# Clean-up of the gather-and-sum stage: unused helpers and the start-up fills with their semaphore targets

A Trainium2 kernel in raw Bass, reviewed for correctness before it was run.

## The reference

~~~python
import numpy as np
import jax
import jax.numpy as jnp
def _softmax(x, axis=-1):
    return jax.nn.softmax(x, axis=axis)
def _gelu(x):
    return jax.nn.gelu(x, approximate=True)
def _silu(x):
    return jax.nn.silu(x)
def _sigmoid(x):
    return jax.nn.sigmoid(x)
def _layernorm(x, axis=-1, eps=1e-05):
    m = jnp.mean(x, axis=axis, keepdims=True)
    v = jnp.var(x, axis=axis, keepdims=True)
    return (x - m) / jnp.sqrt(v + eps)
def _scatter_add(tgt, idx, src, axis=0):
    return tgt.at[idx].add(src)
def _segment_sum(src, seg, n):
    return jax.ops.segment_sum(src, seg, n)
kernel_name = 'mk_gnn_resnorm_d4_gnn_r8_5413b1'
def setup_inputs(seed: int=0):
    np.random.seed(seed)
    _w = jnp.asarray
    def _rec_inputs():
        import jax
        import jax.numpy as jnp
        _gk = jax.random.key(seed)
        x = -0.000202 + 1 * jax.random.normal(jax.random.fold_in(_gk, 1), (12500, 64), jnp.float32)
        _s = jax.random.randint(jax.random.fold_in(_gk, 2), (100000,), 0, 12500, jnp.int32)
        _d = jax.random.randint(jax.random.fold_in(_gk, 3), (100000,), 0, 12500, jnp.int32)
        _loop = jnp.arange(12500, dtype=jnp.int32)
        src = jnp.concatenate([_s, _d, _loop])
        dst = jnp.concatenate([_d, _s, _loop])
        _o = jnp.argsort(dst, stable=True)
        src = src[_o]
        dst = dst[_o]
        edge_attr_64 = 5.93493e-05 + 1.00006 * jax.random.normal(jax.random.fold_in(_gk, 13), (212500, 64), jnp.float32)
        node_vec = 0.0014194 + 1.00024 * jax.random.normal(jax.random.fold_in(_gk, 15), (12500,), jnp.float32)
        return (x, src, dst, edge_attr_64, node_vec)
    x, src, dst, edge_attr_64, node_vec = _rec_inputs()
    def _L0_gnn_setup():
        import jax, jax.numpy as jnp
        import numpy as np
        N_NODES = 12500
        N_EDGES = 150000
        D_NODE = 64
        D_EDGE = 64
        HIDDEN = 128
        EPS = 1e-05
        def _layer_norm(h, g, b):
            mu = jnp.mean(h, axis=-1, keepdims=True)
            var = jnp.mean(jnp.square(h - mu), axis=-1, keepdims=True)
            return (h - mu) * jax.lax.rsqrt(var + EPS) * g + b
        key = jax.random.key(seed)
        ks = jax.random.split(key, 10)
        d_in = D_NODE + D_EDGE
        s0 = 1.0 / np.sqrt(d_in)
        s1 = 1.0 / np.sqrt(HIDDEN)
        return {'x': jax.random.normal(ks[0], (N_NODES, D_NODE), dtype=jnp.float32), 'edge_index': jax.random.randint(ks[1], (2, N_EDGES), 0, N_NODES, dtype=jnp.int64), 'edge_attr': jax.random.normal(ks[2], (N_EDGES, D_EDGE), dtype=jnp.float32), 'W0': jax.random.uniform(ks[3], (d_in, HIDDEN), jnp.float32, -s0, s0), 'b0': jnp.zeros((HIDDEN,), jnp.float32), 'W1': jax.random.uniform(ks[4], (HIDDEN, HIDDEN), jnp.float32, -s1, s1), 'b1': jnp.zeros((HIDDEN,), jnp.float32), 'W2': jax.random.uniform(ks[5], (HIDDEN, D_NODE), jnp.float32, -s1, s1), 'b2': jnp.zeros((D_NODE,), jnp.float32), 'ln_g': jnp.ones((D_NODE,), jnp.float32), 'ln_b': jnp.zeros((D_NODE,), jnp.float32)}
    _L0_gnn_all = _L0_gnn_setup()
    _L0_gnn_in = {k: v for k, v in _L0_gnn_all.items() if k in ('W0', 'b0', 'W1', 'b1', 'W2', 'b2', 'ln_g', 'ln_b')}
    del _L0_gnn_all
    def _L1_gnn_setup():
        import jax, jax.numpy as jnp
        import numpy as np
        N, E, F_IN, HID, OUT = (12500, 125000, 64, 64, 64)
        def _sage_conv(h, src, dst, W_l, b_l, W_r):
            n = h.shape[0]
            summed = jax.ops.segment_sum(h[src], dst, num_segments=n)
            cnt = jax.ops.segment_sum(jnp.ones_like(dst, dtype=h.dtype), dst, num_segments=n)
            agg = summed / jnp.maximum(cnt, 1.0)[:, None]
            return agg @ W_l.T + b_l + h @ W_r.T
        key = jax.random.key(seed)
        ks = jax.random.split(key, 8)
        s = 1.0 / np.sqrt(F_IN)
        return {'x': jax.random.normal(ks[0], (N, F_IN), dtype=jnp.float32), 'edge_index': jax.random.randint(ks[1], (2, E), 0, N, dtype=jnp.int64), 'W1_l': jax.random.normal(ks[2], (HID, F_IN), dtype=jnp.float32) * s, 'b1_l': jnp.zeros((HID,), dtype=jnp.float32), 'W1_r': jax.random.normal(ks[3], (HID, F_IN), dtype=jnp.float32) * s, 'W2_l': jax.random.normal(ks[4], (OUT, HID), dtype=jnp.float32) * s, 'b2_l': jnp.zeros((OUT,), dtype=jnp.float32), 'W2_r': jax.random.normal(ks[5], (OUT, HID), dtype=jnp.float32) * s}
    _L1_gnn_all = _L1_gnn_setup()
    _L1_gnn_in = {k: v for k, v in _L1_gnn_all.items() if k in ('W1_l', 'b1_l', 'W1_r', 'W2_l', 'b2_l', 'W2_r')}
    del _L1_gnn_all
    def _L2_gnn_setup():
        import jax, jax.numpy as jnp
        import numpy as np
        N, E, D, ED, G = (12500, 200000, 64, 64, 512)
        LN_EPS = 1e-05
        def _gine_conv(x, src, dst, edge_attr, We, be, Wm, bm, eps):
            ea = jax.nn.silu(edge_attr @ We + be)
            msg = jax.nn.silu(jnp.maximum(x[src] + ea, 0.0) @ Wm + bm)
            agg = jax.ops.segment_sum(msg, dst, num_segments=x.shape[0])
            return agg + (1.0 + eps) * x
        def _graph_norm(x, g, gamma, beta):
            f = x.shape[1]
            cnt = jax.ops.segment_sum(jnp.ones((x.shape[0],), x.dtype), g, num_segments=G) * f
            cnt = jnp.maximum(cnt, 1.0)
            mean = jax.ops.segment_sum(x.sum(-1), g, num_segments=G) / cnt
            var = jax.ops.segment_sum((x * x).sum(-1), g, num_segments=G) / cnt - mean ** 2
            xn = (x - mean[g][:, None]) / jnp.sqrt(var + LN_EPS)[g][:, None]
            return xn * gamma + beta
        key = jax.random.key(seed)
        ks = jax.random.split(key, 16)
        s_e = 1.0 / np.sqrt(ED)
        s_n = 1.0 / np.sqrt(D)
        inp = {'x': jax.random.normal(ks[0], (N, D), jnp.float32), 'edge_index': jax.random.randint(ks[1], (2, E), 0, N, dtype=jnp.int32), 'edge_attr': jax.random.normal(ks[2], (E, ED), jnp.float32), 'node2graph': jnp.sort(jax.random.randint(ks[3], (N,), 0, G, dtype=jnp.int32)), 'We1': jax.random.normal(ks[4], (ED, D), jnp.float32) * s_e, 'be1': jnp.zeros((D,), jnp.float32), 'Wm1': jax.random.normal(ks[5], (D, D), jnp.float32) * s_n, 'bm1': jnp.zeros((D,), jnp.float32), 'eps1': jnp.array([0.1], jnp.float32), 'gamma1': jnp.ones((D,), jnp.float32), 'beta1': jnp.zeros((D,), jnp.float32), 'We2': jax.random.normal(ks[6], (ED, D), jnp.float32) * s_e, 'be2': jnp.zeros((D,), jnp.float32), 'Wm2': jax.random.normal(ks[7], (D, D), jnp.float32) * s_n, 'bm2': jnp.zeros((D,), jnp.float32), 'eps2': jnp.array([0.1], jnp.float32), 'gamma2': jnp.ones((D,), jnp.float32), 'beta2': jnp.zeros((D,), jnp.float32)}
        return inp
    _L2_gnn_all = _L2_gnn_setup()
    _L2_gnn_in = {k: v for k, v in _L2_gnn_all.items() if k in ('We1', 'be1', 'Wm1', 'bm1', 'eps1', 'gamma1', 'beta1', 'We2', 'be2', 'Wm2', 'bm2', 'eps2', 'gamma2', 'beta2')}
    del _L2_gnn_all
    def _L3_gnn_setup():
        import jax, jax.numpy as jnp
        import numpy as np
        N, E, D, H = (6250, 100000, 64, 4)
        key = jax.random.key(seed)
        ks = jax.random.split(key, 10)
        scale = 1.0 / np.sqrt(D)
        return {'node_embeddings': jax.random.normal(ks[0], (N, D), jnp.float32), 'node_sign_influence': jax.random.normal(ks[1], (N,), jnp.float32), 'src': jax.random.randint(ks[2], (E,), 0, N, jnp.int32), 'tgt': jax.random.randint(ks[3], (E,), 0, N, jnp.int32), 'Wq': jax.random.normal(ks[4], (D, H * D), jnp.float32) * scale, 'bq': jnp.zeros((H * D,), jnp.float32), 'Wk': jax.random.normal(ks[5], (D, H * D), jnp.float32) * scale, 'bk': jnp.zeros((H * D,), jnp.float32), 'Wv': jax.random.normal(ks[6], (D, H * D), jnp.float32) * scale, 'bv': jnp.zeros((H * D,), jnp.float32), 'Wo': jax.random.normal(ks[7], (H * D, D), jnp.float32) * (1.0 / np.sqrt(H * D)), 'bo': jnp.zeros((D,), jnp.float32)}
    _L3_gnn_all = _L3_gnn_setup()
    _L3_gnn_in = {k: v for k, v in _L3_gnn_all.items() if k in ('Wq', 'bq', 'Wk', 'bk', 'Wv', 'bv', 'Wo', 'bo')}
    del _L3_gnn_all
    return {'x': x, 'src': src, 'dst': dst, 'edge_attr_64': edge_attr_64, 'node_vec': node_vec, 'L0_gnn_W0': _L0_gnn_in['W0'], 'L0_gnn_b0': _L0_gnn_in['b0'], 'L0_gnn_W1': _L0_gnn_in['W1'], 'L0_gnn_b1': _L0_gnn_in['b1'], 'L0_gnn_W2': _L0_gnn_in['W2'], 'L0_gnn_b2': _L0_gnn_in['b2'], 'L0_gnn_ln_g': _L0_gnn_in['ln_g'], 'L0_gnn_ln_b': _L0_gnn_in['ln_b'], 'L1_gnn_W1_l': _L1_gnn_in['W1_l'], 'L1_gnn_b1_l': _L1_gnn_in['b1_l'], 'L1_gnn_W1_r': _L1_gnn_in['W1_r'], 'L1_gnn_W2_l': _L1_gnn_in['W2_l'], 'L1_gnn_b2_l': _L1_gnn_in['b2_l'], 'L1_gnn_W2_r': _L1_gnn_in['W2_r'], 'L2_gnn_We1': _L2_gnn_in['We1'], 'L2_gnn_be1': _L2_gnn_in['be1'], 'L2_gnn_Wm1': _L2_gnn_in['Wm1'], 'L2_gnn_bm1': _L2_gnn_in['bm1'], 'L2_gnn_eps1': _L2_gnn_in['eps1'], 'L2_gnn_gamma1': _L2_gnn_in['gamma1'], 'L2_gnn_beta1': _L2_gnn_in['beta1'], 'L2_gnn_We2': _L2_gnn_in['We2'], 'L2_gnn_be2': _L2_gnn_in['be2'], 'L2_gnn_Wm2': _L2_gnn_in['Wm2'], 'L2_gnn_bm2': _L2_gnn_in['bm2'], 'L2_gnn_eps2': _L2_gnn_in['eps2'], 'L2_gnn_gamma2': _L2_gnn_in['gamma2'], 'L2_gnn_beta2': _L2_gnn_in['beta2'], 'L3_gnn_Wq': _L3_gnn_in['Wq'], 'L3_gnn_bq': _L3_gnn_in['bq'], 'L3_gnn_Wk': _L3_gnn_in['Wk'], 'L3_gnn_bk': _L3_gnn_in['bk'], 'L3_gnn_Wv': _L3_gnn_in['Wv'], 'L3_gnn_bv': _L3_gnn_in['bv'], 'L3_gnn_Wo': _L3_gnn_in['Wo'], 'L3_gnn_bo': _L3_gnn_in['bo']}
def reference(x, src, dst, edge_attr_64, node_vec, L0_gnn_W0, L0_gnn_b0, L0_gnn_W1, L0_gnn_b1, L0_gnn_W2, L0_gnn_b2, L0_gnn_ln_g, L0_gnn_ln_b, L1_gnn_W1_l, L1_gnn_b1_l, L1_gnn_W1_r, L1_gnn_W2_l, L1_gnn_b2_l, L1_gnn_W2_r, L2_gnn_We1, L2_gnn_be1, L2_gnn_Wm1, L2_gnn_bm1, L2_gnn_eps1, L2_gnn_gamma1, L2_gnn_beta1, L2_gnn_We2, L2_gnn_be2, L2_gnn_Wm2, L2_gnn_bm2, L2_gnn_eps2, L2_gnn_gamma2, L2_gnn_beta2, L3_gnn_Wq, L3_gnn_bq, L3_gnn_Wk, L3_gnn_bk, L3_gnn_Wv, L3_gnn_bv, L3_gnn_Wo, L3_gnn_bo):
    import jax
    import jax.numpy as jnp
    def _L0_gnn_ref(x, edge_index, edge_attr, W0, b0, W1, b1, W2, b2, ln_g, ln_b):
        import jax, jax.numpy as jnp
        import numpy as np
        N_NODES = 12500
        N_EDGES = 150000
        D_NODE = 64
        D_EDGE = 64
        HIDDEN = 128
        EPS = 1e-05
        def _layer_norm(h, g, b):
            mu = jnp.mean(h, axis=-1, keepdims=True)
            var = jnp.mean(jnp.square(h - mu), axis=-1, keepdims=True)
            return (h - mu) * jax.lax.rsqrt(var + EPS) * g + b
        col = edge_index[1]
        agg = jax.ops.segment_sum(edge_attr, col, num_segments=N_NODES)
        h = jnp.concatenate([x, agg], axis=-1)
        h = jax.nn.relu(h @ W0 + b0)
        h = jax.nn.relu(h @ W1 + b1)
        h = h @ W2 + b2
        h = _layer_norm(h, ln_g, ln_b)
        return h + x
    def _L1_gnn_ref(x, edge_index, W1_l, b1_l, W1_r, W2_l, b2_l, W2_r):
        import jax, jax.numpy as jnp
        import numpy as np
        N, E, F_IN, HID, OUT = (12500, 125000, 64, 64, 64)
        def _sage_conv(h, src, dst, W_l, b_l, W_r):
            n = h.shape[0]
            summed = jax.ops.segment_sum(h[src], dst, num_segments=n)
            cnt = jax.ops.segment_sum(jnp.ones_like(dst, dtype=h.dtype), dst, num_segments=n)
            agg = summed / jnp.maximum(cnt, 1.0)[:, None]
            return agg @ W_l.T + b_l + h @ W_r.T
        src, dst = (edge_index[0], edge_index[1])
        h = jax.nn.relu(_sage_conv(x, src, dst, W1_l, b1_l, W1_r))
        return _sage_conv(h, src, dst, W2_l, b2_l, W2_r)
    def _L2_gnn_ref(x, edge_index, edge_attr, node2graph, We1, be1, Wm1, bm1, eps1, gamma1, beta1, We2, be2, Wm2, bm2, eps2, gamma2, beta2):
        import jax, jax.numpy as jnp
        import numpy as np
        N, E, D, ED, G = (12500, 200000, 64, 64, 512)
        LN_EPS = 1e-05
        def _gine_conv(x, src, dst, edge_attr, We, be, Wm, bm, eps):
            ea = jax.nn.silu(edge_attr @ We + be)
            msg = jax.nn.silu(jnp.maximum(x[src] + ea, 0.0) @ Wm + bm)
            agg = jax.ops.segment_sum(msg, dst, num_segments=x.shape[0])
            return agg + (1.0 + eps) * x
        def _graph_norm(x, g, gamma, beta):
            f = x.shape[1]
            cnt = jax.ops.segment_sum(jnp.ones((x.shape[0],), x.dtype), g, num_segments=G) * f
            cnt = jnp.maximum(cnt, 1.0)
            mean = jax.ops.segment_sum(x.sum(-1), g, num_segments=G) / cnt
            var = jax.ops.segment_sum((x * x).sum(-1), g, num_segments=G) / cnt - mean ** 2
            xn = (x - mean[g][:, None]) / jnp.sqrt(var + LN_EPS)[g][:, None]
            return xn * gamma + beta
        src, dst = (edge_index[0], edge_index[1])
        identity = x
        out = _gine_conv(x, src, dst, edge_attr, We1, be1, Wm1, bm1, eps1)
        out = _graph_norm(out, node2graph, gamma1, beta1)
        out = jnp.maximum(out, 0.0)
        out = _gine_conv(x, src, dst, edge_attr, We2, be2, Wm2, bm2, eps2)
        out = _graph_norm(out, node2graph, gamma2, beta2)
        out = out + identity
        return jnp.maximum(out, 0.0)
    def _L3_gnn_ref(node_embeddings, node_sign_influence, src, tgt, Wq, bq, Wk, bk, Wv, bv, Wo, bo):
        import jax, jax.numpy as jnp
        import numpy as np
        N, D = node_embeddings.shape
        H = Wq.shape[1] // D
        sqrt_d = np.float32(np.sqrt(D))
        Q = (node_embeddings @ Wq + bq).reshape(N, H, D)
        K = (node_embeddings @ Wk + bk).reshape(N, H, D)
        V = (node_embeddings @ Wv + bv).reshape(N, H, D)
        scores = jnp.einsum('ehd,ehd->eh', Q[src], K[tgt]) / sqrt_d
        scores = scores * node_sign_influence[src][:, None]
        m = jax.ops.segment_max(scores, src, num_segments=N)
        ex = jnp.exp(scores - m[src])
        s = jax.ops.segment_sum(ex, src, num_segments=N)
        attn = ex / (s[src] + 1e-10)
        out = jax.ops.segment_sum(V[tgt] * attn[:, :, None], src, num_segments=N)
        return out.reshape(N, H * D) @ Wo + bo
    edge_index = jnp.stack([src, dst])
    batch0 = jnp.zeros((12500,), jnp.int32)
    x = _layernorm(x + _L0_gnn_ref(x, edge_index, edge_attr_64, L0_gnn_W0, L0_gnn_b0, L0_gnn_W1, L0_gnn_b1, L0_gnn_W2, L0_gnn_b2, L0_gnn_ln_g, L0_gnn_ln_b), axis=-1)
    x = _layernorm(x + _L1_gnn_ref(x, edge_index, L1_gnn_W1_l, L1_gnn_b1_l, L1_gnn_W1_r, L1_gnn_W2_l, L1_gnn_b2_l, L1_gnn_W2_r), axis=-1)
    x = _layernorm(x + _L2_gnn_ref(x, edge_index, edge_attr_64, batch0, L2_gnn_We1, L2_gnn_be1, L2_gnn_Wm1, L2_gnn_bm1, L2_gnn_eps1, L2_gnn_gamma1, L2_gnn_beta1, L2_gnn_We2, L2_gnn_be2, L2_gnn_Wm2, L2_gnn_bm2, L2_gnn_eps2, L2_gnn_gamma2, L2_gnn_beta2), axis=-1)
    x = _layernorm(x + _L3_gnn_ref(x, node_vec, src, dst, L3_gnn_Wq, L3_gnn_bq, L3_gnn_Wk, L3_gnn_bk, L3_gnn_Wv, L3_gnn_bv, L3_gnn_Wo, L3_gnn_bo), axis=-1)
    return x
_drawn_inputs = setup_inputs
def setup_inputs(seed=0):
    import zlib
    import numpy as np
    out = dict(_drawn_inputs(seed))
    spreads = {'L0_gnn_b0': (0.0, 0.387),
     'L0_gnn_b1': (0.0, 0.1),
     'L0_gnn_b2': (0.0, 0.1),
     'L0_gnn_ln_g': (1.0, 0.2),
     'L0_gnn_ln_b': (0.0, 0.1),
     'L1_gnn_b1_l': (0.0, 0.1),
     'L1_gnn_b2_l': (0.0, 0.1),
     'L2_gnn_be1': (0.0, 0.1),
     'L2_gnn_bm1': (0.0, 0.1),
     'L2_gnn_gamma1': (1.0, 0.2),
     'L2_gnn_beta1': (0.0, 0.1),
     'L2_gnn_be2': (0.0, 0.342),
     'L2_gnn_bm2': (0.0, 0.1),
     'L2_gnn_gamma2': (1.0, 0.2),
     'L2_gnn_beta2': (0.0, 0.1),
     'L3_gnn_bq': (0.0, 0.537),
     'L3_gnn_bk': (0.0, 0.8),
     'L3_gnn_bv': (0.0, 0.1),
     'L3_gnn_bo': (0.0, 0.1)}
    factors = {}
    for name, (base, spread) in spreads.items():
        noise = np.random.default_rng([zlib.crc32(name.encode()), seed]).standard_normal(out[name].shape)
        drawn = base * np.exp(spread * noise) if base else spread * noise
        out[name] = jnp.asarray(drawn.astype(out[name].dtype))
    for name, factor in factors.items():
        out[name] = (out[name] * factor).astype(out[name].dtype)
    return out
~~~

## The kernel before

This version passed the check below.

Parts that the change does not touch are left out, as marked.

~~~python
from contextlib import ExitStack
import concourse.bass as bass
from concourse import mybir
F32 = mybir.dt.float32
BF16 = mybir.dt.bfloat16
I32 = mybir.dt.int32
ALU = mybir.AluOpType
ACT = mybir.ActivationFunctionType
AX = mybir.AxisListType
P = 128
N = 12500
D = 64
E = 212500
NT = -(-N // P)
NPAD = NT * P
TILES = -(-E // (P * 8)) * 8
LASTROW = E - (P - 1) * TILES
LO = 16
class List:
    def __init__(self, name, shift, fields):
        self.name, self.shift, self.width = name, shift, 1 << shift
        self.buckets = (NPAD >> shift) + 1
        self.hi = -(-self.buckets // LO)
        self.bins = self.hi * LO
        self.chunks = -(-(TILES + self.buckets) // 16) * 16
        self.jt = -(-self.chunks // P)
        self.fields = fields
BY_DST = List("dst", 7, 4)
BY_SRC = List("src", 5, 2)
LISTS = (BY_DST, BY_SRC)
J = 8
NG = 7
NGROUPS = NT // NG
LN_EPS = 1e-5
HEADS = 4
NO_SCORE = -1e30
NO_MAX = -1e29
ABSENT = 4096
class Count:
    def __init__(self, sem, start=0):
        self.sem, self.start, self.n = sem, start, 0
    def inc(self, ins):
        ins.then_inc(self.sem, 1)
        self.n += 1
    def wait(self, eng):
        eng.wait_ge(self.sem, self.start + self.n)
def bcast(ap, shape):
    return ap.broadcast_to(shape)
def sort_edges(nc, src, dst, tables, chunk_bucket, l_hist):
    with ExitStack() as ctx:
        def sb(name, shape, dt):
            return ctx.enter_context(nc.sbuf_tensor("sort_" + name, shape, dt))
        def ps(name, shape, dt=F32):
            return ctx.enter_context(nc.psum_tensor("sort_" + name, shape, dt))
        def sem(name):
            return ctx.enter_context(nc.semaphore("sort_" + name))
        node = {"dst": sb("dst", [P, TILES], I32), "src": sb("src", [P, TILES], I32)}
        other = {"dst": node["src"], "src": node["dst"]}
        bucket = {l.name: sb(l.name + "_bucket", [P, TILES], F32) for l in LISTS}
        row = {l.name: sb(l.name + "_row", [P, TILES, l.fields], I32) for l in LISTS}
        tmp = sb("tmp", [P, TILES], I32)
        HG = TILES // 16
        parts = {l.name: (sb(l.name + "_hi", [P, TILES], BF16), sb(l.name + "_lo", [P, TILES], BF16)) for l in LISTS}
        hot = {l.name: (sb(l.name + "_hothi", [P, HG, l.hi], BF16), sb(l.name + "_hotlo", [P, HG, LO], BF16)) for l in LISTS}
        iota_i = sb("iota_i", [P, 512], I32)
        iota_b = sb("iota_b", [P, 32], BF16)
        iota_f = sb("iota_f", [P, 512], F32)
        rowj = sb("rowj", [P, 32], F32)
        rowj_i = sb("rowj_i", [P, 32], I32)
        before = sb("before", [P, P], BF16)
        notbefore = sb("notbefore", [P, P], BF16)
        ones_row = sb("ones_row", [1, P], F32)
        hist = {l.name: ps(l.name + "_hist", [l.hi, LO]) for l in LISTS}
        hist_sb = {l.name: sb(l.name + "_histsb", [l.hi, LO], F32) for l in LISTS}
        line = {l.name: sb(l.name + "_line", [1, 6, l.bins], F32) for l in LISTS}
        line_i = {l.name: sb(l.name + "_linei", [1, l.bins], I32) for l in LISTS}
        rank = {l.name: ps(l.name + "_rank", [P, l.bins]) for l in LISTS}
        ends_ps = {l.name: ps(l.name + "_endsps", [P, l.bins]) for l in LISTS}
# ... lines 79 to 81 left out
        G = 8
        onehot = {l.name: sb(l.name + "_onehot", [P, 2, G, l.bins], BF16) for l in LISTS}
        prod = {l.name: sb(l.name + "_prod", [P, l.bins], F32) for l in LISTS}
        slot = {l.name: sb(l.name + "_slot", [P, G], F32) for l in LISTS}
# ... lines 86 to 108 left out
        TABLE_STEPS = sum(2 + l.jt for l in LISTS) + 2
        CONSTS = 8
        LINE_STEPS = 8 * len(LISTS)
        SLOT_STEPS = 5 * len(LISTS)
        with nc.Block() as block:
# ... lines 114 to 132 left out
            def _(dve):
# ... lines 134 to 140 left out
                p.inc(dve.memset(row["dst"][:, :, 3:4], 0))
                p.inc(dve.tensor_scalar(row["dst"][:, :, 2:3], tmp[:].unsqueeze(2), E - 1, None, ALU.min))
                dve.wait_ge(loaded, 64)
                p.wait(dve)
                for l in LISTS:
                    key, oth, w = node[l.name], other[l.name], row[l.name]
                    p.inc(dve.tensor_scalar(w[:, :, 0:1], oth[:].unsqueeze(2), N - 1, None, ALU.min))
                    p.inc(dve.tensor_scalar(w[:, :, 1:2], key[:].unsqueeze(2), l.width - 1, None, ALU.bitwise_and))
                    p.inc(dve.tensor_scalar(tmp[:], key[:], l.shift, None, ALU.logical_shift_right))
                    p.wait(dve)
                    p.inc(dve.tensor_copy(bucket[l.name][:], tmp[:]))
                    p.wait(dve)
                    p.inc(dve.tensor_scalar(tmp[:], tmp[:], LO - 1, None, ALU.bitwise_and))
                    p.wait(dve)
                    p.inc(dve.tensor_copy(parts[l.name][1][:], tmp[:]))
                    p.wait(dve)
                    p.inc(dve.tensor_scalar(tmp[:], key[:], l.shift + 4, None, ALU.logical_shift_right))
                    p.wait(dve)
                    p.inc(dve.tensor_copy(parts[l.name][0][:], tmp[:]))
                    p.wait(dve)
                def count_onehots(i):
                    for l in LISTS:
                        for part, width, hot_part in ((parts[l.name][0], l.hi, hot[l.name][0]), (parts[l.name][1], LO, hot[l.name][1])):
                            dve.tensor_tensor(hot_part[:], part[:, bass.ds(i * HG, HG)].unsqueeze(2).broadcast_to([P, HG, width]),
                                              iota_b[:, 0:width].unsqueeze(1).broadcast_to([P, HG, width]), ALU.is_equal).then_inc(hot_ready, 1)
                count_onehots(0)
                with dve.Fori(1, 16) as i:
# ... lines 168 to 174 left out
                for l in LISTS:
                    ln = line[l.name]
                    p.inc(dve.tensor_copy(line_i[l.name][:], ln[:, 0, :]))
                    p.wait(dve)
                    p.inc(dve.tensor_scalar(line_i[l.name][:], line_i[l.name][:], P - 1, None, ALU.add))
                    p.wait(dve)
                    p.inc(dve.tensor_scalar(line_i[l.name][:], line_i[l.name][:], 7, None, ALU.logical_shift_right))
                    p.wait(dve)
                    p.inc(dve.tensor_copy(ln[:, 1, :], line_i[l.name][:]))
# ... lines 184 to 188 left out
                    p.wait(dve)
                    p.inc(dve.tensor_scalar(ln[:, 3, :], ln[:, 3, :], float(P), None, ALU.mult))
                dve.wait_ge(ends_done, 2)
                q = Count(table_ready)
                for l in LISTS:
                    q.inc(dve.tensor_copy(ends[l.name][:], ends_ps[l.name][:]))
                    q.wait(dve)
                    for j in range(l.jt):
                        q.inc(dve.tensor_scalar(prod[l.name][:], ends[l.name][:], rowj[:, j:j + 1], 0.0, ALU.is_le, ALU.add, accum_out=of_chunk[l.name][:, j:j + 1]))
                        q.wait(dve)
                    q.inc(dve.tensor_scalar(of_chunk_i[l.name][:], of_chunk[l.name][:], float(l.buckets - 1), None, ALU.min))
                empty_v = empty[:].rearrange("p (c f) -> p c f", f=2)
                q.inc(dve.memset(empty[:], 0))
# ... lines 202 to 204 left out
                def rank_onehots(i, k):
                    for l in LISTS:
                        dve.tensor_tensor(onehot[l.name][:, k], bucket[l.name][:, bass.ds(i * G, G)].unsqueeze(2).broadcast_to([P, G, l.bins]),
                                          iota_f[:, 0:l.bins].unsqueeze(1).broadcast_to([P, G, l.bins]), ALU.is_equal).then_inc(onehot_ready, 1)
                def rank_group(i, k):
                    steps = Count(slot_step, i * SLOT_STEPS)
                    for t in range(G):
                        for l in LISTS:
                            dve.wait_ge(rank_ready[l.name], i * G + t + 1)
                            dve.tensor_tensor_reduce(prod[l.name][:], onehot[l.name][:, k, t, :], rank[l.name][:], 1.0, 0.0, ALU.mult, ALU.add,
                                                     slot[l.name][:, t:t + 1]).then_inc(rank_read[l.name], 1)
                    for l in LISTS:
# ... lines 217 to 219 left out
                        steps.wait(dve)
                        steps.inc(dve.tensor_scalar(si[:, 1, :], si[:, 0, :], P - 1, None, ALU.bitwise_and))
                        steps.inc(dve.tensor_scalar(si[:, 2, :], si[:, 0, :], 7, None, ALU.logical_shift_right))
                        steps.wait(dve)
                        steps.inc(dve.scalar_tensor_tensor(at[l.name][k][:], si[:, 1, :], float(l.chunks), si[:, 2, :], ALU.mult, ALU.add))
# ... lines 225 to 227 left out
                GROUPS = TILES // G
# ... lines 229 to 248 left out
            def _(pe):
                def count_tile(t, first):
                    for l in LISTS:
                        h, w = hot[l.name]
                        pe.matmul(hist[l.name][:], h[:, t, :], w[:, t, :], start=first, stop=False, skip_group_check=True).then_inc(hot_used, 1)
                def count_rest():
                    with pe.Fori(1, HG) as t:
                        for l in LISTS:
                            h, w = hot[l.name]
                            pe.matmul(hist[l.name][:], h[:, bass.ds(t, 1), :].squeeze(1), w[:, bass.ds(t, 1), :].squeeze(1), start=False, stop=False, skip_group_check=True).then_inc(hot_used, 1)
                pe.wait_ge(hot_ready, 4)
                count_tile(0, True)
                count_rest()
                with pe.Fori(1, 16) as i:
                    pe.wait_ge(hot_ready, i * 4 + 4)
                    count_tile(0, False)
                    count_rest()
                pe.wait_ge(consts, CONSTS)
# ... lines 267 to 269 left out
                for l in LISTS:
                    pe.matmul(rank[l.name][:], ones_row[:], line[l.name][:, 3, :], start=True, stop=False, skip_group_check=True)
                def rank_group(i, k, first=False):
                    pe.wait_ge(onehot_ready, i * 2 + 2)
                    for t in range(G):
                        for l in LISTS:
                            hot_t = onehot[l.name][:, k, t, :]
                            pe.matmul(rank[l.name][:], before[:], hot_t, start=False, stop=False, skip_group_check=True).then_inc(rank_ready[l.name], 1)
                        for l in LISTS:
                            hot_t = onehot[l.name][:, k, t, :]
                            pe.wait_ge(rank_read[l.name], i * G + t + 1)
                            pe.matmul(rank[l.name][:], notbefore[:], hot_t, start=False, stop=False, skip_group_check=True).then_inc(tile_summed, 1)
                with pe.Fori(0, TILES // G, 2) as i:
                    rank_group(i, 0)
# ... lines 284 to 297 left out
            def _(pool):
                pool.wait_ge(filled, 64)
                def scatter_group(i, k):
                    pool.wait_ge(slot_step, i * SLOT_STEPS + SLOT_STEPS)
                    pool.nop(nofuse=True)
                    for t in range(G):
                        for l in LISTS:
                            pool.indirect_dma_start(tables[l.name], bass.IndirectOffsetOnAxis(ap=at[l.name][k][:, t:t + 1], axis=0),
                                                    stage[l.name][k][:, t, :], None).then_inc(scattered[k], 16)
                with pool.Fori(0, TILES // G, 2) as i:
                    scatter_group(i, 0)
# ... lines 309 to 311 left out
WEIGHTS = [
# ... lines 313 to 321 left out
ROWS = ("L0_gnn_b2", "L0_gnn_ln_g", "L0_gnn_ln_b", "L1_gnn_b1_l", "L1_gnn_b2_l", "L2_gnn_gamma2", "L2_gnn_beta2", "L3_gnn_bo")
def load_shared(nc, keep, by_dst, a, tables, chunk_bucket):
    s = {}
    def sb(name, shape, dt=F32, stack=keep):
        s[name] = stack.enter_context(nc.sbuf_tensor(name, shape, dt))
    with ExitStack() as ctx:
        loaded = ctx.enter_context(nc.semaphore("shared_loaded"))
        cleared = ctx.enter_context(nc.semaphore("shared_cleared"))
        made = ctx.enter_context(nc.semaphore("shared_made"))
        transposed = ctx.enter_context(nc.semaphore("shared_transposed"))
# ... lines 332 to 358 left out
        table = ctx.enter_context(nc.sbuf_tensor("shared_table", [P, BY_DST.chunks, BY_DST.fields], I32))
        iota_i = ctx.enter_context(nc.sbuf_tensor("shared_iota", [P, P], I32))
        raw = ctx.enter_context(nc.sbuf_tensor("shared_raw", [D, 4, D], F32))
        flip = [ctx.enter_context(nc.psum_tensor(f"shared_flip{i}", [D, 512], F32)) for i in range(4)]
        flip_k = ctx.enter_context(nc.psum_tensor("shared_flipk", [D, 512], F32))
        last = N - (NT - 1) * P
        n_loads = 2 + 2 + 5 + 4 + 4 + 1 + len(ROWS) + 6 + 1 + 2
        with nc.Block() as block:
            @block.sync
            def _(sp):
# ... lines 369 to 383 left out
                for i, w in enumerate(("L1_gnn_W1_l", "L1_gnn_W1_r", "L1_gnn_W2_l", "L1_gnn_W2_r")):
                    load(raw[:, i, :], a[w])
                load(s["eps"][:], a["L2_gnn_eps2"].unsqueeze(0).broadcast_to([P, 1]))
                for i, w in enumerate(ROWS):
                    load(s["rows"][:, i, :], a[w].unsqueeze(0).broadcast_to([P, D]))
                for w in "qkv":
                    load(s["W" + w][0:D, :], a["L3_gnn_W" + w])
# ... lines 391 to 412 left out
            def _(dve):
# ... lines 414 to 427 left out
                dve.wait_ge(cleared, 11 + HEADS)
    return s
def gather_sum(nc, name, s, rows, index, counted, edge=None, ea=None):
    width = D + 1 if counted else D
    groups = BY_DST.chunks // J
    with ExitStack() as ctx:
        def sb(n, shape, dt=F32):
            return [ctx.enter_context(nc.sbuf_tensor(f"{name}_{n}{k}", shape, dt)) for k in range(2)]
        def ps(n, shape):
            return [ctx.enter_context(nc.psum_tensor(f"{name}_{n}{k}", shape, F32)) for k in range(2)]
        def sem(n):
            return ctx.enter_context(nc.semaphore(f"{name}_{n}"))
        idx = sb("idx", [P, J], I32)
        got = sb("got", [P, J, width])
        onehot = sb("onehot", [P, J, P])
        banks = 2 if counted else 1
        per_bank = J // banks
        total = ps("total", [P, banks, 512])
        idx_copied = sem("idx_copied")
        gathered = [sem(f"gathered{k}") for k in range(2)]
        onehot_ready = sem("onehot_ready")
        summed = sem("summed")
        added = sem("added")
        started = sem("started")
        if edge:
            flipped = ps("flipped", [D, 512])
            turned = sb("turned", [D + 1, J, P])
            product = ps("product", [P, J, D])
            made = sb("made", [P, J, D])
            flip_ready = sem("flip_ready")
            flip_used = sem("flip_used")
            product_ready = sem("product_ready")
            made_ready = sem("made_ready")
            ea_moved = [sem(f"ea_moved{k}") for k in range(2)]
        if edge == "message":
            attr = sb("attr", [P, J, D])
        def per_group(run):
            def go(eng):
                run(0, 0, True)
                run(1, 1, True)
                with eng.Fori(2, groups - 1, 2) as g:
                    run(g, 0, False)
                    run(g + 1, 1, False)
            return go
        def uses(g, k):
            return (g - k) // 2 + 1 if isinstance(g, int) else None
        def dma_count(g, k, n):
            return (g - k) * (8 * n) + 16 * n
        with nc.Block() as block:
            @block.gpsimd
            def _(pool):
                def group(g, k, first):
                    if not first:
                        pool.wait_ge(summed, g - 1)
                    pool.tensor_copy(idx[k][:], index[:, bass.ds(g * J, J)]).then_inc(idx_copied, 1)
                    pool.wait_ge(idx_copied, g + 1)
                    pool.nop(nofuse=True)
                    for t in range(J):
                        pool.indirect_dma_start(got[k][:, t, 0:D], None, rows, bass.IndirectOffsetOnAxis(ap=idx[k][:, t:t + 1], axis=0)).then_inc(gathered[k], 16)
                per_group(group)(pool)
            @block.tensor
            def _(pe):
                pe.wait_ge(started, 2 + 2 * counted + 2 * bool(edge))
                def group(g, k, first):
                    pe.wait_ge(gathered[k], dma_count(g, k, J))
                    if edge == "message":
                        pe.wait_ge(ea_moved[k], dma_count(g, k, 1))
                    if edge:
                        for h in range(2):
                            if not (first and k == 0):
                                pe.wait_ge(flip_used, 2 * g - 1 + h)
                            for t in range(4 * h, 4 * h + 4):
                                to = flipped[h][:, (t - 4 * h) * P:(t - 4 * h + 1) * P]
                                ins = pe.matmul(to, got[k][:, t, 0:D], s["ident"][:], start=True, stop=edge == "attr")
                                if edge == "message":
                                    ins = pe.matmul(to, attr[k][:, t, :], s["ident"][:], start=False, stop=True)
                            ins.then_inc(flip_ready, 1)
                        if not first:
                            pe.wait_ge(made_ready, g - 1)
                        for h in range(2):
                            pe.wait_ge(flip_used, 2 * g + 1 + h)
                            for t in range(4 * h, 4 * h + 4):
                                ins = pe.matmul(product[k][:, t, :], turned[k][:, t, :], s["We" if edge == "attr" else "Wm"][:], start=True, stop=True)
                        ins.then_inc(product_ready, 1)
                    pe.wait_ge(onehot_ready, g + 1)
                    if not first:
                        pe.wait_ge(added, J * (g - 1))
                    if edge == "message":
                        pe.wait_ge(made_ready, g + 1)
                    for t in range(J):
                        what = made[k][:, t, :] if edge == "message" else got[k][:, t, :]
                        at = (t % per_bank) * width
                        ins = pe.matmul(total[k][:, t // per_bank, at:at + width], onehot[k][:, t, :], what, start=True, stop=True)
                    ins.then_inc(summed, 1)
                per_group(group)(pe)
            @block.vector
            def _(dve):
                dve.memset(s["acc"][:], 0.0).then_inc(started, 1)
                dve.memset(idx[0][:], 0).then_inc(started, 1) if False else dve.memset(onehot[0][:], 0.0).then_inc(started, 1)
                if counted:
                    for k in range(2):
                        dve.memset(got[k][:, :, D:D + 1], 1.0).then_inc(started, 1)
                if edge:
                    for k in range(2):
                        dve.memset(turned[k][D:D + 1, :, :], 1.0).then_inc(started, 1)
                dve.wait_ge(started, 2 + 2 * counted + 2 * bool(edge))
                def compare(g, k):
                    dve.tensor_tensor(onehot[k][:], s["dst_local"][:, bass.ds(g * J, J)].unsqueeze(2).broadcast_to([P, J, P]),
                                      s["iota_row"][:].unsqueeze(1).broadcast_to([P, J, P]), ALU.is_equal).then_inc(onehot_ready, 1)
                def add(g, k):
                    buckets = [dve.value_load(s["dst_bucket"][0:1, bass.ds(g * J + t, 1)], min_val=0, max_val=BY_DST.buckets - 1) for t in range(J)]
                    dve.wait_ge(summed, g + 1)
                    for t in range(J):
                        if not (isinstance(g, int) and g == 0 and t == 0):
                            dve.wait_ge(added, g * J + t)
                        at = (t % per_bank) * width
                        to = s["acc"][:, bass.ds(buckets[t], 1), 0:width].squeeze(1)
                        dve.tensor_tensor(to, to, total[k][:, t // per_bank, at:at + width], ALU.add).then_inc(added, 1)
                def group(g, k, first):
                    if not first:
                        dve.wait_ge(summed, g - 1)
                    compare(g, k)
                    add(g, k)
                per_group(group)(dve)
            if edge:
                @block.scalar
                def _(act):
                    act.wait_ge(started, 2 + 2 * counted + 2)
                    def group(g, k, first):
                        for h in range(2):
                            act.wait_ge(flip_ready, 2 * g + 1 + h)
                            if not first and h == 0:
                                act.wait_ge(product_ready, g - 1)
                            act.activation(turned[k][0:D, 4 * h:4 * h + 4, :].rearrange("d t p -> d (t p)"), flipped[h][:],
                                           ACT.Copy if edge == "attr" else ACT.Relu).then_inc(flip_used, 1)
                        act.wait_ge(product_ready, g + 1)
                        if not first:
                            if edge == "attr":
                                act.wait_ge(ea_moved[k], dma_count(g - 2, k, 1))
                            else:
                                act.wait_ge(summed, g - 1)
                        act.activation(made[k][:], product[k][:], ACT.Silu).then_inc(made_ready, 1)
                    per_group(group)(act)
                @block.sync
                def _(sp):
                    def group(g, k, first):
                        there = ea[:, bass.ds(g * J, J), :]
                        if edge == "attr":
                            sp.wait_ge(made_ready, g + 1)
                            sp.dma_start(there, made[k][:]).then_inc(ea_moved[k], 16)
                        else:
                            if not first:
                                sp.wait_ge(flip_used, 2 * g - 2)
                            sp.dma_start(attr[k][:], there).then_inc(ea_moved[k], 16)
                    per_group(group)(sp)
                    if edge == "attr":
                        for k in range(2):
                            sp.wait_ge(ea_moved[k], groups // 2 * 16)
def row(s, name, n):
    return s["rows"][:, ROWS.index(name), :].unsqueeze(1).broadcast_to([P, n, D])
class Roots:
    def __init__(self, ctx, nc, name):
        self.asked = ctx.enter_context(nc.semaphore(name + "_var_ready"))
        self.given = ctx.enter_context(nc.semaphore(name + "_root_ready"))
NORM_STEPS = 6
def layer_norm(dve, c, v, sq, stat, out, roots, n_root):
# ... lines 594 to 596 left out
    c.wait(dve)
    c.inc(dve.tensor_scalar(stat[:, 1, :], stat[:, 0, :], 1.0 / D, None, ALU.mult))
    c.wait(dve)
    c.inc(dve.tensor_tensor(v, v, stat[:, 1, :].unsqueeze(2).broadcast_to([P, n, D]), ALU.subtract))
    c.wait(dve)
    c.inc(dve.tensor_tensor(sq, v, v, ALU.mult))
# ... lines 603 to 606 left out
    c.wait(dve)
    c.inc(dve.tensor_tensor(out, v, stat[:, 3, :].unsqueeze(2).broadcast_to([P, n, D]), ALU.mult))
def norm_root(act, s, stat, roots, n_root):
    act.wait_ge(roots.asked, n_root + 1)
    act.activation(stat[:, 3, :], stat[:, 2, :], ACT.Sqrt, bias=s["ln_eps"][:, 0:1], scale=1.0 / D).then_inc(roots.given, 1)
def nodes(nc, name, s, kind, rows_out, H=None):
    SPLIT = ((0, 4), (4, NG))
    hidden = 2 if kind == "mlp" else 0
    with ExitStack() as ctx:
        def sb(n, shape, dt=F32):
            return ctx.enter_context(nc.sbuf_tensor(f"{name}_{n}", shape, dt))
        def ps(n, shape):
            return ctx.enter_context(nc.psum_tensor(f"{name}_{n}", shape, F32))
        def sem(n):
            return ctx.enter_context(nc.semaphore(f"{name}_{n}"))
# ... lines 622 to 640 left out
        elif kind == "sage1":
            STEPS, JOIN, weights = 6, 4, ()
        else:
            STEPS, JOIN, weights = 6 + NORM_STEPS, 4, ()
        with nc.Block() as block:
            @block.vector
            def _(dve):
                with dve.Fori(0, NGROUPS) as i:
                    c = Count(step, i * STEPS)
                    tiles = bass.ds(i * NG, NG)
                    if kind == "mlp":
                        c.inc(dve.tensor_copy(joined[:, :, 0:D], s["X"][:, tiles, :]))
                        c.inc(dve.tensor_copy(joined[:, :, D:], s["acc"][:, tiles, 0:D]))
                    else:
                        c.inc(dve.tensor_scalar(count[:], s["acc"][:, tiles, D:D + 1].squeeze(2), 1.0, None, ALU.max))
                        c.wait(dve)
                        c.inc(dve.reciprocal(count[:], count[:]))
                        c.wait(dve)
                        c.inc(dve.tensor_tensor(joined[:, :, 0:D], s["acc"][:, tiles, 0:D], count[:].unsqueeze(2).broadcast_to([P, NG, D]), ALU.mult))
                        c.inc(dve.tensor_copy(joined[:, :, D:], (s["X"] if kind == "sage1" else H)[:, tiles, :]))
                    dve.wait_ge(y_ready, i + 1)
                    if kind == "mlp":
# ... lines 663 to 671 left out
                    elif kind == "sage1":
                        c.inc(dve.tensor_tensor(v[:], y_ps[:], row(s, "L1_gnn_b1_l", NG), ALU.add))
                        c.wait(dve)
                        c.inc(dve.tensor_scalar(H[:, tiles, :], v[:], 0.0, None, ALU.max))
                    else:
                        c.inc(dve.tensor_tensor(v[:], y_ps[:], row(s, "L1_gnn_b2_l", NG), ALU.add))
                        c.wait(dve)
# ... lines 679 to 700 left out
            def _(act):
                with act.Fori(0, NGROUPS) as i:
                    for n in range(1 + hidden):
                        act.wait_ge(dense_ready, i * (1 + hidden) + n + 1)
                        frm = dense[n - 1] if n else flipped
                        for b, (t0, t1) in enumerate(SPLIT):
                            to = act_in[n][:, t0:t1, :].rearrange("k t p -> k (t p)")
                            if n:
                                ins = act.activation(to, frm[:, b, 0:(t1 - t0) * P], ACT.Relu, bias=s["b0" if n == 1 else "b1"][:, 0:1])
                            else:
                                ins = act.activation(to, frm[:, b, 0:(t1 - t0) * P], ACT.Copy)
                            ins.then_inc(act_ready, 1)
# ... lines 713 to 715 left out
            def _(sp):
                with sp.Fori(0, NGROUPS) as i:
                    sp.wait_ge(step, i * STEPS + STEPS)
                    sp.dma_start(rows_out.rearrange("(t p) f -> p t f", p=P)[:, bass.ds(i * NG, NG), :],
                                 (H if kind == "sage1" else s["X"])[:, bass.ds(i * NG, NG), :]).then_inc(stored, 16)
                sp.wait_ge(stored, NGROUPS * 16)
def graph_norm(nc, s, o, rows_out):
    with ExitStack() as ctx:
        def sb(n, shape, dt=F32):
            return ctx.enter_context(nc.sbuf_tensor(f"norm_{n}", shape, dt))
        def sem(n):
            return ctx.enter_context(nc.semaphore(f"norm_{n}"))
# ... lines 728 to 732 left out
        tot = ctx.enter_context(nc.psum_tensor("norm_tot", [P, 2], F32))
# ... lines 734 to 737 left out
        STEPS = 12 + NORM_STEPS
# ... lines 739 to 742 left out
        with nc.Block() as block:
# ... lines 744 to 757 left out
            def _(dve):
                c = Count(step)
                X, acc = s["X"], s["acc"][:, 0:NT, 0:D]
                c.inc(dve.tensor_scalar(st[:, 0:1], s["eps"][:], 1.0, None, ALU.add))
                c.wait(dve)
                c.inc(dve.scalar_tensor_tensor(o[:], X[:], st[:, 0:1], acc, ALU.mult, ALU.add))
                dve.wait_ge(masked, 1)
                c.wait(dve)
                c.inc(dve.tensor_scalar(o[:, NT - 1, :], o[:, NT - 1, :], real[:, 0:1], None, ALU.mult))
                c.wait(dve)
                dve.tensor_reduce(part[:, 0:1], o[:].rearrange("p t f -> p (t f)"), AX.X, ALU.add).then_inc(parts_ready, 1)
# ... lines 769 to 796 left out
def score_tables(nc, s, T):
    per_tile = P // BY_SRC.width
    SPLIT = ((0, 4), (4, NG))
    with ExitStack() as ctx:
        def sb(n, shape, dt=F32):
            return ctx.enter_context(nc.sbuf_tensor(f"keys_{n}", shape, dt))
        def ps(n, shape):
            return ctx.enter_context(nc.psum_tensor(f"keys_{n}", shape, F32))
        def sem(n):
            return ctx.enter_context(nc.semaphore(f"keys_{n}"))
# ... lines 807 to 822 left out
        K = 1 + HEADS
        with nc.Block() as block:
            @block.vector
            def _(dve):
                dve.tensor_scalar(scale[:], s["influence"][:], float(D) ** -0.5, None, ALU.mult).then_inc(scaled, 1)
                dve.memset(zero[:], 0.0).then_inc(scaled, 1)
                dve.wait_ge(scaled, 2)
                with dve.Fori(0, NGROUPS) as i:
                    tiles = bass.ds(i * NG, NG)
                    sc = scale[:, tiles].unsqueeze(2)
                    dve.tensor_tensor(xs[:, :, 0:D], s["X"][:, tiles, :], sc.broadcast_to([P, NG, D]), ALU.mult).then_inc(xs_ready, 1)
                    dve.tensor_copy(xs[:, :, D:D + 1], sc).then_inc(xs_ready, 1)
                    for h in range(HEADS):
# ... lines 836 to 861 left out
            def _(act):
                with act.Fori(0, NGROUPS) as i:
                    for n in range(K):
                        act.wait_ge(dense_ready, i * K + n + 1)
                        for b, (t0, t1) in enumerate(SPLIT):
                            to = (qT if n else xsT)[:, t0:t1, :].rearrange("k t p -> k (t p)")
                            if n > 1 and b == 0:
                                act.wait_ge(t_ready, i * HEADS + n - 1)
                            act.activation(to, (q_ps if n else xs_ps)[:, b, 0:(t1 - t0) * P], ACT.Copy).then_inc(act_ready, 1)
            @block.sync
            def _(sp):
# ... lines 873 to 878 left out
def load_src_list(nc, keep, s, tables, chunk_bucket):
    def sb(name, shape, dt=F32):
        s[name] = keep.enter_context(nc.sbuf_tensor(name, shape, dt))
# ... lines 882 to 886 left out
    with nc.sbuf_tensor("list_table", [P, BY_SRC.chunks, BY_SRC.fields], I32) as table, \
            nc.semaphore("list_loaded") as loaded, nc.semaphore("list_ready") as ready, nc.Block() as block:
# ... lines 889 to 901 left out
def attention(nc, s, rows, T):
    W = BY_SRC.width
    K = D + 1 + W
    groups = BY_SRC.chunks // J
    HALF = J // 2
    with ExitStack() as ctx:
        def sb1(n, shape, dt=F32):
            return ctx.enter_context(nc.sbuf_tensor(f"att_{n}", shape, dt))
        def sb(n, shape, dt=F32):
            return [sb1(f"{n}{k}", shape, dt) for k in range(2)]
        def ps(n):
            return ctx.enter_context(nc.psum_tensor(f"att_{n}", [P, 2, HALF, P], F32))
        def sem(n):
            return ctx.enter_context(nc.semaphore(f"att_{n}"))
# ... lines 916 to 945 left out
        STEPS = 2 + 3 * J + 2
# ... lines 947 to 954 left out
        with nc.Block() as block:
            @block.gpsimd
            def _(pool):
# ... lines 958 to 961 left out
                def group(g, k, first):
                    if not first:
                        pool.wait_ge(sums_ready, g - 1)
                    pool.tensor_copy(idx[k][:], s["dst_index"][:, bass.ds(g * J, J)]).then_inc(idx_copied, 1)
                    pool.wait_ge(idx_copied, g + 1)
                    pool.nop(nofuse=True)
                    for t in range(J):
                        pool.indirect_dma_start(got[k][:, t, 0:D], None, rows, bass.IndirectOffsetOnAxis(ap=idx[k][:, t:t + 1], axis=0)).then_inc(gathered[k], 16)
                per_group(pool, group)
            @block.sync
# ... lines 972 to 1074 left out
def attention_out(nc, s, out):
    B = P // BY_SRC.width
    last = N - (NT - 1) * P
    with ExitStack() as ctx:
        def sb(n, shape, dt=F32):
            return ctx.enter_context(nc.sbuf_tensor(f"fin_{n}", shape, dt))
        def ps(n, shape):
            return [ctx.enter_context(nc.psum_tensor(f"fin_{n}{k}", shape, F32)) for k in range(2)]
        def sem(n):
            return ctx.enter_context(nc.semaphore(f"fin_{n}"))
# ... lines 1085 to 1090 left out
        y_ps = ctx.enter_context(nc.psum_tensor("fin_y", [P, NG, D], F32))
# ... lines 1092 to 1103 left out
        DIV = 3
        STEPS = DIV + 2 + NORM_STEPS
# ... lines 1106 to 1169 left out
def gnn(nc, a, out):
    def dram(name, shape, dt=F32):
        return nc.dram_tensor(name, shape, dt, kind="Internal").ap()
# ... lines 1173 to 1177 left out
    T = dram("T", [D + 1, BY_SRC.buckets, P])
    sort_edges(nc, a["src"], a["dst"], tables, chunk_bucket, hist)
    with ExitStack() as keep:
        with ExitStack() as by_dst:
            s = load_shared(nc, keep, by_dst, a, tables, chunk_bucket)
            H = by_dst.enter_context(nc.sbuf_tensor("H", [P, NT, D], F32))
# ... lines 1184 to 1195 left out
_INS = ["x", "src", "dst", "edge_attr_64", "node_vec"] + [n for n, _ in WEIGHTS]
def kernel(**inputs):
# ... lines 1198 to 1203 left out
    for name in _INS:
        a = _np.ascontiguousarray(inputs[name])
        arrays[f"in_{name}_dram"] = a
        aps[name] = nc.dram_tensor(f"in_{name}_dram", a.shape, _mybir.dt.from_np(a.dtype), kind="ExternalInput").ap()
    out = nc.dram_tensor("out_0_dram", (N, D), _mybir.dt.float32, kind="ExternalOutput").ap()
# ... lines 1209 to 1212 left out
~~~

## The change

The change tidies the kernel without altering what it computes. It drops two helper functions that nothing calls, and an initial zero fill of the first one-hot buffer, which was written as a conditional expression with a branch that could never run. The `compare` step writes the one-hot buffer in full before any matmul reads it, so the fill did no work. The targets of the waits on `started` fall by one to match.

~~~diff
--- before.py
+++ after.py
@@ -43,10 +43,8 @@
         ins.then_inc(self.sem, 1)
         self.n += 1
     def wait(self, eng):
         eng.wait_ge(self.sem, self.start + self.n)
-def bcast(ap, shape):
-    return ap.broadcast_to(shape)
 def sort_edges(nc, src, dst, tables, chunk_bucket, l_hist):
     with ExitStack() as ctx:
         def sb(name, shape, dt):
             return ctx.enter_context(nc.sbuf_tensor("sort_" + name, shape, dt))
@@ -468,10 +466,8 @@
                 with eng.Fori(2, groups - 1, 2) as g:
                     run(g, 0, False)
                     run(g + 1, 1, False)
             return go
-        def uses(g, k):
-            return (g - k) // 2 + 1 if isinstance(g, int) else None
         def dma_count(g, k, n):
             return (g - k) * (8 * n) + 16 * n
         with nc.Block() as block:
             @block.gpsimd
@@ -486,9 +482,9 @@
                         pool.indirect_dma_start(got[k][:, t, 0:D], None, rows, bass.IndirectOffsetOnAxis(ap=idx[k][:, t:t + 1], axis=0)).then_inc(gathered[k], 16)
                 per_group(group)(pool)
             @block.tensor
             def _(pe):
-                pe.wait_ge(started, 2 + 2 * counted + 2 * bool(edge))
+                pe.wait_ge(started, 1 + 2 * counted + 2 * bool(edge))
                 def group(g, k, first):
                     pe.wait_ge(gathered[k], dma_count(g, k, J))
                     if edge == "message":
                         pe.wait_ge(ea_moved[k], dma_count(g, k, 1))
@@ -522,16 +518,15 @@
                 per_group(group)(pe)
             @block.vector
             def _(dve):
                 dve.memset(s["acc"][:], 0.0).then_inc(started, 1)
-                dve.memset(idx[0][:], 0).then_inc(started, 1) if False else dve.memset(onehot[0][:], 0.0).then_inc(started, 1)
                 if counted:
                     for k in range(2):
                         dve.memset(got[k][:, :, D:D + 1], 1.0).then_inc(started, 1)
                 if edge:
                     for k in range(2):
                         dve.memset(turned[k][D:D + 1, :, :], 1.0).then_inc(started, 1)
-                dve.wait_ge(started, 2 + 2 * counted + 2 * bool(edge))
+                dve.wait_ge(started, 1 + 2 * counted + 2 * bool(edge))
                 def compare(g, k):
                     dve.tensor_tensor(onehot[k][:], s["dst_local"][:, bass.ds(g * J, J)].unsqueeze(2).broadcast_to([P, J, P]),
                                       s["iota_row"][:].unsqueeze(1).broadcast_to([P, J, P]), ALU.is_equal).then_inc(onehot_ready, 1)
                 def add(g, k):
@@ -551,9 +546,9 @@
                 per_group(group)(dve)
             if edge:
                 @block.scalar
                 def _(act):
-                    act.wait_ge(started, 2 + 2 * counted + 2)
+                    act.wait_ge(started, 1 + 2 * counted + 2)
                     def group(g, k, first):
                         for h in range(2):
                             act.wait_ge(flip_ready, 2 * g + 1 + h)
                             if not first and h == 0:
~~~

## The check

The check is the build for the chip, then a run in the instruction-level simulator with its race detector on. The run must end, and the outputs must be finite and agree with the reference within bounds. The ways it can end:

A. it passes
B. a data race: two accesses to the same memory (SBUF, PSUM or DRAM) that nothing orders, a PSUM bank conflict among them
C. a semaphore race: a wait that different increments can meet, or an increment or clear that is not ordered with a wait and can change what the wait sees
D. deadlock or hang: instructions wait on each other for ever, whether the build finds the cycle, the simulator stops, or the run times out
E. NaN or inf turns up in an output or on the way
F. wrong values: finite, but they differ from the reference by more than the check allows
G. a read of memory that was never written or still holds another tile's data, or an access out of bounds
H. the build refuses the kernel: no space, an operand or instruction that the hardware rules do not allow, or a check of the builder such as low-precision accumulation
I. the chip stops the program with an error

## The review, before the run

**Start-up semaphore, the riskiest part.** `started` is raised only by the vector engine.
- The remaining increments are one for `dve.memset(s["acc"][:], 0.0)`, two for the `got[k][:, :, D:D + 1]` fills when `counted`, and two for the `turned[k][D:D + 1, :, :]` fills when `edge` is set.
- The totals are 1 for a plain sum, 3 for counted, 3 for edge, and 5 if both were set.
- The waits are `1 + 2 * counted + 2 * bool(edge)` on tensor and vector, and `1 + 2 * counted + 2` on scalar, whose block exists only under `if edge:`. Each equals its total.
- `gather_sum` is shown in full, and it holds no fourth wait on `started`. The gpsimd and sync blocks never wait on it.
- A target left at 2 would have hung, and one lowered too far would have let an engine pass before the last fill. Neither occurs, because each wait asks for every increment there is.

**`onehot[0]` without its fill.**
- The first writer is now `compare(0, 0)`, which writes `onehot[k][:]` whole, as [P, J, P].
- The only reader is the `total` matmul, behind `pe.wait_ge(onehot_ready, g + 1)`.
- The next write, in group 2, follows `dve.wait_ge(summed, g - 1)`, that is `summed` ≥ 1, reached when group 0's last matmul completes.
- `onehot[1]` never had a fill and is handled the same way, which supports the removal. No byte is read unwritten.
- The old fill and `compare` were two writes that `started` had to order. That pair is now gone.

**What the `started` wait still protects.**
- `acc`: the first add (g = 0, t = 0) has no `added` wait, so it relies on `dve.wait_ge(started, ...)`. A full count means the `acc` fill has completed. Later adds wait for `added` ≥ g * J + t.
- The ones column of `got`: tensor waits for the full count before its first matmul. The gather DMAs write columns 0:D only, so they do not overlap the fill.
- The ones row of `turned`: scalar writes partitions 0:D and the fill writes partition D. Tensor waits for both.

**The dead branch.** `dve.memset(idx[0][:], 0)` sat behind `if False` and never ran. `idx[k]` is written whole by `pool.tensor_copy`, and the gathers wait for `idx_copied` ≥ g + 1. Nothing depended on that branch.

**Loop counts, unchanged.**
- TILES is 1664, there are 99 buckets, `chunks` is 1776 and `groups` is 222. The pairs 0, 1 and then 2 to 221 cover all of them.
- `dma_count(0, 0, 8)` is 128, and for g = 2 it is 256: eight gathers of 16 per use of a buffer.
- `summed` rises by one per group and `added` by eight. No target mixes these with `started`.

**PSUM, shapes and numerics.** No matmul, start flag, bank or shape changes. SBUF allocations are the same, so space cannot be a new problem. The arithmetic is the same, and so is the result.

**Hazard cover by timing.** The removed fill delayed the vector engine slightly at the start. Nothing needed that delay: tensor and scalar wait on counted semaphores, and gpsimd already ran ahead of the fills before the change.

**Removed helpers.** `uses` was local to `gather_sum`, and no line there calls it. `bcast` was at module level, so a call in an omitted part would raise a NameError while the kernel is built. Every visible broadcast calls `.broadcast_to` directly, the helper `row` included.

The place that deserves the least trust is the removal of `bcast`, since its absence of callers cannot be confirmed in the omitted lines.

A 95%, B 1%, C 0.5%, D 1%, E 0.3%, F 0.4%, G 0.6%, H 1%, I 0.2%.

Forecast: A.

## The result

The version passed the check.

## Which parts matter

Each of these was run through the same check:

- the change without its part at lines 490 to 490 (from `pe.wait_ge(started, 2 + 2 * counted + 2 * bool(edge))`) of the kernel before: deadlocked ("DeadlockException: Deadlock detected! / simulate(): machine quiescent with 12 timeline(s) still parked — deadlock: /   core 0 I-1302: parked on SemWait { wait: SyncWait { sync_type: semaphore, id: 132, ant_name: Some("l0_started"), wait_mode: sem_ge_imm, wait_value: Some(4), wait_reg: None }, receive_overhead_ns: 12 }")
- the change without its part at lines 526 to 526 (from `dve.memset(idx[0][:], 0).then_inc(started, 1) if False else dve.memset`) of the kernel before: passed the check
- the change without its part at lines 533 to 533 (from `dve.wait_ge(started, 2 + 2 * counted + 2 * bool(edge))`) of the kernel before: deadlocked ("DeadlockException: Deadlock detected! / simulate(): machine quiescent with 41 timeline(s) still parked — deadlock: /   core 0 I-1322: parked on DeviceAcquire { device: Engine { engine: PE, component: WAIT_STAGE }, role: OTHER, parts: DeviceParts { mask: 65535, mode: 0 } }")

## Why

The change removes one increment of `started` and lowers three wait targets by one. Its safety rests on that arithmetic and on whether anything needed the removed fill.

**Count against target.** Only the vector engine raises `started`. After the change it adds 1 for `dve.memset(s["acc"][:], 0.0)`, 2 if `counted`, and 2 if `edge`. Tensor and vector wait for `1 + 2 * counted + 2 * bool(edge)`. Scalar, which exists only under `if edge:`, waits for `1 + 2 * counted + 2`. Each target equals its total.

**The slip in one direction is a hang.** With line 490 left as before, the tensor engine stayed parked on `l0_started` with `wait_value: Some(4)`. A 4 there means that exactly one of `counted` and `edge` holds, so the remaining fills give 3. All three increments stand in the vector block, and no later line raises the semaphore, so the wait can never be met.

With line 533 left as before, the waiter is the vector engine. Its own fills come first in code order, then its wait asks for one more than they gave. `compare` comes after that wait, so `onehot_ready` never rises, and the tensor engine's `pe.wait_ge(onehot_ready, g + 1)` cannot be met. The printed line of that run names an instruction parked on acquiring the tensor engine's wait stage. That fits an engine stuck behind the vector engine, but the line does not name the semaphore. Leaving only scalar's target high was not run.

**The slip in the other direction passed.** With the fill at line 526 kept and the targets lowered, `started` ends one above every target, and the check passed. Where `counted` or `edge` is set, the last fill in code order, for k = 1, is the one the wait no longer covers. A likely reason that it did no harm is a second order behind the first. `compare(0, 0)` follows every fill in the vector engine's code. The tensor engine waits for `onehot_ready` in group 0 before it reaches group 1, the first reader of `got[1]` or `turned[1]`. This relies on vector instructions completing in order; no run isolates it. The same run shows that keeping the fill does no harm to the result.

**Nobody needed the fill.** `compare` writes `onehot[k][:]` whole. The `total` matmuls read it only after `pe.wait_ge(onehot_ready, g + 1)`. The buffer is written again in group 2 only after `dve.wait_ge(summed, g - 1)`, that is, after group 0's last matmul. `onehot[1]` never had a fill. The full version passed a check that counts a read of never-written memory as a failure, and no such read was reported.

**The first add.** At g = 0, t = 0 the add into `acc` has no `added` wait. `dve.wait_ge(started, ...)` at the full count orders it after the zero fill. The `summed` wait before the add carries the same order, since the tensor engine waits for the full count before its first matmul. Dropping that wait altogether was not run.

**The removed names.** `bcast` and `uses` were plain Python helpers. A call reached while the kernel is built would have raised an error, and the kernel was built and passed.

The evidence does not settle whether each fill still needs the `started` wait or is already ordered by `onehot_ready` and `flip_used`.

## On a chip

No chip run is shown. The Trainium skill's page "VectorE: DVE Perf Modes" says that a same-engine read after a write can see stale data on silicon when the two instructions are consecutive and no semaphore stands between them. The first add into `acc` reads what an earlier vector instruction wrote, with other vector instructions between, and by the code the full-count wait on `started` covers it. The simulator pass does not itself show how the chip would behave there.

## The review in hindsight

The forecast was right. The deciding step was adding up the increments of `started` for each flag setting and setting each sum against its wait, together with finding that `compare` writes the one-hot buffer in full.

The review said "A target left at 2 would have hung". The runs bear this out for the tensor and vector waits; scalar's was not run.

The sentence "one lowered too far would have let an engine pass before the last fill" is right about what the count covers, but it does not say whether this slip breaks the kernel. The run that keeps the fill is that slip by one, and it passed. The review named no guard of the fills of `got` and `turned` other than `started`. The `onehot_ready` wait, on a count raised after all the fills in the vector engine's code, also stands before the tensor engine's reads of the ones column of `got` and of `turned[1]`. It does not stand before the first read of `turned[0]`, which comes ahead of that wait in group 0.

Least trust went to `bcast`. The full version's build and pass closed that point.

## What to carry to other kernels

When an instruction that raises a semaphore is removed, list every wait on that semaphore on every engine, and recompute the total for each flag setting. A target left one too high deadlocked in both runs that tried it; a target one below the total passed, so a pass does not prove that a target is exact. Before a fill is dropped, find the first full write of the buffer and the wait that holds its first reader behind that write.
